# A change to a kernel

A Trainium2 kernel in raw Bass. Each change is traced through the code before it is run; then its result is given, and at the end why.

## The kernel

This version passes the check below. Parts that the changes do not touch are left out, as marked.

~~~python
from contextlib import ExitStack
import concourse.bass as bass
from concourse import mybir
F32 = mybir.dt.float32
BF16 = mybir.dt.bfloat16
I32 = mybir.dt.int32
ALU = mybir.AluOpType
ACT = mybir.ActivationFunctionType
AX = mybir.AxisListType
P = 128
EPS = 1e-5
class Step:
    TURN = 1
    def __init__(self, turns, plus):
        self.turns, self.plus = turns, plus
        self.place = plus % self.TURN
        self.turn = turns + plus // self.TURN if plus >= self.TURN else turns
        self.n = turns * self.TURN + plus
    def __add__(self, k):
        return type(self)(self.turns, self.plus + k)
class Batch(Step):
    TURN = 2
class Tile(Step):
    TURN = 4
def bcast(ap, axis, n):
    ap = ap.unsqueeze(axis)
    shape = list(ap.shape)
    shape[axis] = n
    return ap.to_broadcast(shape)
def adaln_mamba_moe(nc, x, gamma, beta, W_in, W_inT, conv_w, conv_b, W_outT, A, AT, BmT, Cm,
                    w1, b1, w2, b2, wr, br, cT, wmod, out):
    B, L, D = x.shape
    T = B * L
    DI = W_outT.shape[0]
    NS = A.shape[0]
    E, _, FF = w1.shape
    KD = D // P
    KC = DI // P
    KF = FF // P
    JT = L // P
    NT = T // P
    CH = P // NS
    NC = L // CH
    LEVELS = NC.bit_length() - 1
    TAPS = conv_w.shape[2]
    SLOTS = (T - E) // P + E
    NM = wmod.shape[1] // D
    GB = (NM - 1) * D
    WE = KD * FF
    FAR = 2 * T
    table = nc.dram_tensor("token_rows", [T, 3 * D], F32).ap()
    mod_dram = nc.dram_tensor("mod_rows", [B, NM * D], F32).ap()
    gb_dram = nc.dram_tensor("gb_rows", [B, D], F32).ap()
    bias_dram = nc.dram_tensor("bias_parts", [3, E * (FF + D)], BF16).ap()
    ctx = ExitStack()
    with ctx:
        def sb(name, shape, dt=F32):
            return ctx.enter_context(nc.sbuf_tensor(name, shape, dt))
        def sem(name):
            return ctx.enter_context(nc.semaphore(name))
# ... lines 61 to 63 left out
        w_out = proj[:, 2048:3072].rearrange("p (k n) -> p k n", k=KC)
# ... lines 65 to 67 left out
        mod_post = mods[:, 1024:2560].rearrange("p (b v d) -> p b v d", b=2, v=3)
        h_sb = mods[:, 2560:3584].rearrange("p (j d) -> p j d", j=JT)
        xn_sb = mods[:, 3584:4608].rearrange("p (j d) -> p j d", j=JT)
        xh = sb("xh", [P, 2, JT, D])
        trans = sb("trans", [P, 2 * KD * L])
        xnT = trans[:, 0:1024].rearrange("p (k t) -> p k t", k=KD)
        h2T = trans[:, 1024:2048].rearrange("p (k t) -> p k t", k=KD)
        y_sb = sb("y_sb", [P, KC, L])
        rec = sb("rec", [P, JT, 2 * D])
        g_in = sb("g_in", [P, KD, NS])
        own_row = sb("own_row", [P, CH])
        ident = sb("ident", [P, P])
# ... lines 80 to 84 left out
        gb_col = cols[:, 0:4].rearrange("p (v k) -> p v k", v=2)
# ... lines 86 to 90 left out
        stat = sb("stat", [P, 2, JT, 6])
        stat_c = sb("stat_c", [P, JT, 6])
        mr = sb("mr", [P, 3, 2, JT])
        tmp = sb("tmp", [P, 4, JT])
        const4 = sb("const4", [P, 5, JT])
        half4, inv4, quart4, eps4, mhalf4 = (const4[:, i, :] for i in range(5))
        lt_tok = sb("lt_tok", [P, P], BF16)
        lt_et = sb("lt_et", [P, 2, 2 * P], BF16)
        ones_bf = sb("ones_bf", [P, P], BF16)
# ... lines 100 to 107 left out
        v_sb = experts[0:NS, E - 1, DI:DI + L]
# ... lines 109 to 115 left out
        NB = E * (FF + D) // P
# ... lines 117 to 143 left out
        bias = proj[0:3, :].bitcast(BF16)
# ... lines 145 to 151 left out
        banks = [ctx.enter_context(nc.psum_tensor(f"bank{i}", [P, 512], F32)) for i in range(8)]
        ROT, ROTN = 2, 4
        OUT0 = 6
        rot = [banks[ROT + i][:, :] for i in range(ROTN)]
        state_ps = banks[1]
        ld_w, ld_small, ld_wmod = sem("ld_w"), sem("ld_small"), sem("ld_wmod")
        ld_x = [sem(f"ld_x{i}") for i in range(2)]
# ... lines 159 to 165 left out
        stats_x, stats_h, stats_p = sem("stats_x"), sem("stats_h"), sem("stats_p")
        norm_x, norm_h, norm_p = sem("norm_x"), sem("norm_h"), sem("norm_p")
        h_done, xn_done, xh_done = sem("h_done"), sem("xn_done"), sem("xh_done")
        xn_trans, xnT_done = sem("xn_trans"), sem("xnT_done")
        v_ps, v_done, loc_ps = sem("v_ps"), sem("v_done"), sem("loc_ps")
# ... lines 171 to 174 left out
        so_ps, t_done, y_done = sem("so_ps"), sem("t_done"), sem("y_done")
        op_ps, op_read, x1_done, h2_done = sem("op_ps"), sem("op_read"), sem("x1_done"), sem("h2_done")
        h2_trans, h2T_done, lg_ps, lg_done = (sem("h2_trans"), sem("h2T_done"), sem("lg_ps"),
                                              sem("lg_done"))
# ... lines 179 to 186 left out
        def batches(eng, step):
            step(Batch(0, 0), first=True, last=False)
            with eng.Fori(0, B // 2 - 1) as r:
                step(Batch(r, 1), first=False, last=False)
                step(Batch(r, 2), first=False, last=False)
            step(Batch(B // 2 - 1, 1), first=False, last=True)
        def tiles(eng, step):
            turns = (SLOTS - 1) // Tile.TURN
            with eng.Fori(0, turns) as r:
                for p in range(1, Tile.TURN + 1):
                    step(Tile(r, 0) + p)
            for k in range(turns * Tile.TURN + 1, SLOTS):
                step(Tile(0, 0) + k)
        def is_last(k):
            return isinstance(k.n, int) and k.n == SLOTS - 1
        FIRST_TILE, LAST_TILE = Tile(0, 0), Tile(0, 0) + (SLOTS - 1)
        def hold(eng, s, value):
            eng.wait_ge(s, value)
            eng.sem_inc(held, 1)
        AHEAD = 1
        def start_ahead(eng, *sems):
            for s in sems:
                eng.sem_inc(s, AHEAD)
        MOD_READY = 15
        BIAS_READY = 20
        POWERS_READY = 35
        N_CONST = 23
        NORM = 10
        HOT_READY, DIFF_READY, CNTB_READY, LO_READY, INDEX_READY = 5, 8, 11, 32, 40
        SCAN = LEVELS + 4
        block = ctx.enter_context(nc.Block())
        @block.sync
        def _(sp):
            x_v = x.rearrange("b (j p) d -> b p j d", p=P)
            start_ahead(sp, st_rec)
            def load_in(b):
                sp.dma_start(x_sb[:, b.place], x_v[b.n]).then_inc(ld_x[b.place], 16)
            def load_mod_in(b):
                sp.dma_start(mod_in[:, b.place].rearrange("p v d -> p (v d)"),
                             mod_dram[b.n, 0:2 * D].partition_broadcast(P)).then_inc(ld_x[b.place], 16)
            def load_mod_post(b):
                sp.dma_start(mod_post[:, b.place].rearrange("p v d -> p (v d)"),
                             mod_dram[b.n, 2 * D:GB].partition_broadcast(P)).then_inc(ld_mp[b.place], 16)
            def store_rows(b):
                sp.wait_ge(h2_done, 2 * JT * b.n + 2 * JT)
                sp.dma_start(table.rearrange("(b j p) n -> b p j n", p=P, j=JT)[b.n, :, :, 0:2 * D],
                             rec[:, :, :]).then_inc(st_rec, 16)
# ... lines 234 to 267 left out
            def step(i, first, last):
                if first:
                    return
                if not last:
                    sp.wait_ge(xh_done, 2 * i.n)
                    load_in(i + 1)
                    load_mod_in(i + 1)
                store_rows(i + -1)
                if not last:
                    load_mod_post(i + 1)
            batches(sp, step)
            store_rows(Batch(B // 2 - 1, 1))
            sp.wait_ge(y_done, KC * B)
            sp.wait_ge(so_ps, KC * B)
            for e in (E - 2, E - 1):
                sp.dma_start(experts[:, e, 0:WE].rearrange("p (k n) -> p k n", k=KD),
                             w1[e].rearrange("(k p) n -> p k n", p=P)).then_inc(ld_ex[e], 16)
                sp.dma_start(experts[:, e, WE:].rearrange("p (k n) -> p k n", k=KF),
                             w2[e].rearrange("(k p) n -> p k n", p=P)).then_inc(ld_ex[e], 16)
            sp.wait_ge(op_ps, JT * B)
            sp.wait_ge(st_bias, 16)
            sp.dma_start(bias[:, 0:E * (FF + D)], bias_dram).then_inc(ld_bias, 16)
        @block.scalar
        def _(act):
            start_ahead(act, hid_done, hidT_a)
            for e in range(E - 2):
                act.dma_start(experts[:, e, 0:WE].rearrange("p (k n) -> p k n", k=KD),
                              w1[e].rearrange("(k p) n -> p k n", p=P)).then_inc(ld_ex[e], 16)
                act.dma_start(experts[:, e, WE:].rearrange("p (k n) -> p k n", k=KF),
                              w2[e].rearrange("(k p) n -> p k n", p=P)).then_inc(ld_ex[e], 16)
            act.wait_ge(ld_wmod, 32)
            act.activation(silc[:, 1], silc[:, 0], ACT.Sigmoid).then_inc(su_a, 1)
            act.wait_ge(ld_small, 16 * 12)
            def trans_out(b):
                for k in range(KD):
                    act.wait_ge(xn_trans, KD * b.n + k + 1)
                    act.activation(xnT[:, k, :], banks[k][:, :], ACT.Identity, bias=gb_col[:, 1, k:k + 1],
                                   scale=gb_col[:, 0, k:k + 1]).then_inc(xnT_done, 1)
            def v_out(b):
                act.wait_ge(v_ps, b.n + 1)
                act.activation(v_sb, banks[0][0:NS, :], ACT.Copy).then_inc(v_done, 1)
            def h2_out(b):
                for k in range(KD):
                    act.wait_ge(h2_trans, AHEAD + KD * b.n + k + 1)
                    act.activation(h2T[:, k, :], banks[k][:, :], ACT.Copy).then_inc(h2T_done, 1)
            def step(i, first, last):
                trans_out(i)
                v_out(i)
                for j in range(KC):
                    if not first:
                        act.wait_ge(y_done, KC * (i + -1).n + j + 1)
                    act.wait_ge(xz_ps, 2 * KC * i.n + j + 1)
                    act.activation(zg[:, j, :], rot[j], ACT.Sigmoid).then_inc(zg_done, 1)
                for j in range(KC):
                    act.wait_ge(xz_ps, 2 * KC * i.n + KC + j + 1)
                    act.activation(conv[:, j, :], rot[j], ACT.Identity, bias=cb[:, j:j + 1],
                                   scale=cw[:, j, TAPS - 1:TAPS]).then_inc(tap0_done, 1)
                for j in range(KC):
                    act.wait_ge(conv_done, 3 * KC * i.n + 3 * j + 3)
                    act.activation(conv[:, j, :], conv[:, j, :], ACT.Silu).then_inc(silu_done, 1)
                if not first:
                    h2_out(i + -1)
            batches(act, step)
            h2_out(Batch(B // 2 - 1, 1))
            act.wait_ge(ro_d, DIFF_READY)
            act.activation(r_gate, r_dif, ACT.Sigmoid).then_inc(ro_a, 1)
            def gelu(k):
                for h in range(2):
                    if not k is FIRST_TILE:
                        act.wait_ge(t2_ps, AHEAD + 2 * (k + -1).n)
                    act.wait_ge(f1_ps, 2 * k.n + h + 1)
                    act.activation(hid[:, k.place % 2, 512 * h:512 * h + 512], banks[1 + 2 * (k.place % 2) + h][:, :],
                                   ACT.Gelu).then_inc(hid_done, 1)
            def hidT_low(k):
                act.wait_ge(t2_ps, AHEAD + 2 * k.n + 1)
                act.activation(hidT[:, 0:4, :].rearrange("p i t -> p (i t)"), banks[5][:, :],
                               ACT.Copy).then_inc(hidT_a, 1)
            gelu(FIRST_TILE)
            def tile(k):
                hidT_low(k + -1)
                gelu(k)
# ... lines 349 to 351 left out
        def _(pool):
            made = [0]
            def const(ins):
                made[0] += 1
                ins.then_inc(cst, 1)
                pool.wait_ge(cst, made[0])
# ... lines 358 to 360 left out
                                     base=-NS * (CH - 1), pattern=[[NS, CH]], channel_multiplier=1))
            const(pool.affine_select(out=own_row[:, :], in_=own_row[:, :], compare_op=ALU.is_ge, fill=0.0,
                                     base=NS * CH - 1, pattern=[[-NS, CH]], channel_multiplier=-1))
            for i, v in enumerate((0.5, 1.0 / D, 0.25, EPS, -0.5)):
                const(pool.memset(const4[:, i, :], v))
            const(pool.memset(ident[:, :], 0.0))
            const(pool.affine_select(out=ident[:, :], in_=ident[:, :], compare_op=ALU.not_equal, fill=1.0,
# ... lines 368 to 381 left out
                                allow_small_or_imprecise_dtypes=True))
            const(pool.memset(r_e[:, 0, E:E + 1], float(T)))
            assert made[0] == N_CONST
            def norm(b, st, out, ready, sem):
                me, qe, mo, qo = (st[:, :, c] for c in (1, 2, 4, 5))
                s, d, q, v = (tmp[:, c, :] for c in range(4))
                steps = [0]
                def op(o, a, b_, f):
                    steps[0] += 1
                    pool.tensor_tensor(o, a, b_, f).then_inc(sem, 1)
                def so_far():
                    pool.wait_ge(sem, NORM * b.n + steps[0])
                pool.wait_ge(ready, JT * b.n + JT)
                op(s, me, mo, ALU.add)
                op(d, me, mo, ALU.subtract)
                op(q, qe, qo, ALU.add)
                so_far()
                op(out[:, 0, :], s, half4, ALU.mult)
                op(d, d, d, ALU.mult)
                op(q, q, inv4, ALU.mult)
                so_far()
                op(d, d, quart4, ALU.mult)
                op(q, q, eps4, ALU.add)
                so_far()
                op(v, d, q, ALU.add)
                so_far()
                op(out[:, 1, :], v, mhalf4, ALU.pow)
                so_far()
                assert steps[0] == NORM
            def norms_in(b):
                norm(b, stat[:, 0], mr[:, 0], stats_x, norm_x)
                norm(b, stat[:, 1], mr[:, 1], stats_h, norm_h)
            def residual(b, first):
                pool.wait_ge(ld_mp[b.place], 16 * (b.turn + 1))
                pool.wait_ge(h_done, 2 * JT * b.n + 2 * JT)
                if not first:
                    pool.wait_ge(x1_done, (b + -1).n)
                pool.tensor_tensor(xh[:, b.place], h_sb, bcast(mod_post[:, b.place, 0, :], 1, JT),
                                   ALU.mult).then_inc(xh_done, 1)
                pool.wait_ge(xh_done, 2 * b.n + 1)
                pool.tensor_tensor(xh[:, b.place], xh[:, b.place], x_sb[:, b.place],
                                   ALU.add).then_inc(xh_done, 1)
            norms_in(Batch(0, 0))
            residual(Batch(0, 0), True)
            def step(i, first, last):
                if not last:
                    norms_in(i + 1)
                if not first:
                    norm(i + -1, stat_c, mr[:, 2], stats_p, norm_p)
                pool.wait_ge(op_ps, JT * i.n)
                for j in range(KC):
                    pool.wait_ge(zg_done, KC * i.n + j + 1)
                    pool.wait_ge(t_done, KC * i.n + j + 1)
                    pool.tensor_tensor(y_sb[:, j, :], conv[:, j, :], zg[:, j, :],
                                       ALU.mult).then_inc(y_done, 1)
                if not last:
                    residual(i + 1, first)
            batches(pool, step)
            norm(Batch(B // 2 - 1, 1), stat_c, mr[:, 2], stats_p, norm_p)
            pool.wait_ge(st_rec, AHEAD + 16 * B)
            pool.wait_ge(st_mod, 16 * (2 + B))
            pool.wait_ge(ro_d, INDEX_READY)
            def gather(k):
                pool.tensor_copy(idx_k[:, k.place, :],
                                 idx_i[:, :, bass.ds(k.n, 1)].rearrange("p v o -> p (v o)")).then_inc(idx_done, 1)
                hold(pool, idx_done, k.n + 1)
                pool.indirect_dma_start(
                    out=rows[:, k.place, :], out_offset=None, in_=table,
                    in_offset=bass.IndirectOffsetOnAxis(ap=idx_k[:, k.place, 0:1], axis=0)).then_inc(got[k.place], 16)
            def scatter(k):
                hold(pool, res_done, AHEAD + k.n + 1)
                pool.indirect_dma_start(
                    out=out.rearrange("b l d -> (b l) d"),
                    out_offset=bass.IndirectOffsetOnAxis(ap=idx_k[:, k.place, 1:2], axis=0),
                    in_=res[:, k.place, :], in_offset=None,
                    bounds_check=T - 1, oob_is_err=False).then_inc(put[k.place], 16)
            def turn(k):
                scatter(k)
                hold(pool, put[k.place], 16 * (k.turn + 1))
                gather(k + Tile.TURN)
# ... lines 462 to 474 left out
        def _(dve):
            chained = [0]
            def link(ins, s=su_d):
                chained[0] += 1
                ins.then_inc(s, 1)
                dve.wait_ge(s, chained[0])
# ... lines 481 to 517 left out
            def stats_in(b):
                dve.wait_ge(ld_x[b.place], 32 * (b.turn + 1))
                for j in range(JT):
                    dve.bn_stats(stat[:, 0, j, :], x_sb[:, b.place, j, :]).then_inc(stats_x, 1)
            def modulate(b):
                dve.wait_ge(xh_done, 2 * b.n)
                dve.wait_ge(norm_x, NORM * (b.n + 1))
                for j in range(JT):
                    dve.scalar_tensor_tensor(h_sb[:, j, :], x_sb[:, b.place, j, :], mr[:, 0, 0, j:j + 1],
                                             mod_in[:, b.place, 1, :], ALU.subtract, ALU.mult).then_inc(h_done, 1)
                for j in range(JT):
                    dve.wait_ge(h_done, 2 * JT * b.n + j + 1)
                    dve.scalar_tensor_tensor(h_sb[:, j, :], h_sb[:, j, :], mr[:, 0, 1, j:j + 1],
                                             mod_in[:, b.place, 0, :], ALU.mult, ALU.add).then_inc(h_done, 1)
                for j in range(JT):
                    dve.wait_ge(h_done, 2 * JT * b.n + JT + j + 1)
                    dve.bn_stats(stat[:, 1, j, :], h_sb[:, j, :]).then_inc(stats_h, 1)
            def normalize(b):
                dve.wait_ge(xn_trans, KD * b.n)
                dve.wait_ge(norm_h, NORM * (b.n + 1))
                for j in range(JT):
                    dve.tensor_scalar(xn_sb[:, j, :], h_sb[:, j, :], mr[:, 1, 0, j:j + 1],
                                      mr[:, 1, 1, j:j + 1], ALU.subtract, ALU.mult).then_inc(xn_done, 1)
            def taps(i, j):
                dve.wait_ge(tap0_done, KC * i.n + j + 1)
                for d in range(1, TAPS):
                    if d > 1:
                        dve.wait_ge(conv_done, 3 * KC * i.n + 3 * j + d - 1)
                    dve.scalar_tensor_tensor(conv[:, j, d:], rot[j][:, 0:L - d],
                                             cw[:, j, TAPS - 1 - d:TAPS - d], conv[:, j, d:],
                                             ALU.mult, ALU.add).then_inc(conv_done, 1)
            def chunk_states(i):
                dve.wait_ge(so_ps, KC * i.n)
                dve.wait_ge(loc_ps, i.n + 1)
                dve.tensor_copy(l_state[:, :], state_ps[:, 0:NC]).then_inc(scan_done, 1)
                dve.tensor_copy(e_state[:, :], state_ps[0:NS, 0:NC]).then_inc(scan_done, 1)
            def double(i, lv):
                m = 1 << lv
                dve.wait_ge(scan_ps, (LEVELS + 1) * i.n + lv + 1)
                dve.tensor_tensor(e_state[:, m:], e_state[:, m:], state_ps[0:NS, NC:2 * NC - m],
                                  ALU.add).then_inc(scan_done, 1)
            def all_states(i):
                dve.wait_ge(scan_ps, (LEVELS + 1) * (i.n + 1))
                dve.tensor_tensor(l_state[:, 1:], l_state[:, 1:], state_ps[:, 2 * NC:3 * NC - 1],
                                  ALU.add).then_inc(scan_done, 1)
                dve.wait_ge(scan_done, SCAN * i.n + LEVELS + 3)
                dve.tensor_tensor(spread.rearrange("p (c t) -> p c t", t=CH), bcast(l_state[:, :], 2, CH),
                                  bcast(own_row[:, :], 1, NC), ALU.mult).then_inc(scan_done, 1)
            def add_states(i, j):
                dve.wait_ge(silu_done, KC * i.n + j + 1)
                dve.wait_ge(so_ps, KC * i.n + j + 1)
                dve.tensor_tensor(conv[:, j, :], conv[:, j, :], rot[j], ALU.add).then_inc(t_done, 1)
            def residual_out(b):
                dve.wait_ge(st_rec, AHEAD + 16 * b.n)
                dve.wait_ge(h2_trans, AHEAD + KD * b.n)
                for j in range(JT):
                    dve.wait_ge(op_ps, JT * b.n + j + 1)
                    dve.tensor_tensor(rec[:, j, D:], banks[OUT0 + j % 2][:, 0:D], mod_post[:, b.place, 0, :],
                                      ALU.mult).then_inc(op_read, 1)
                dve.wait_ge(xh_done, 2 * b.n + 2)
                dve.wait_ge(op_read, JT * b.n + JT)
                dve.tensor_tensor(rec[:, :, D:], rec[:, :, D:], xh[:, b.place], ALU.add).then_inc(x1_done, 1)
                dve.wait_ge(x1_done, b.n + 1)
                for j in range(JT):
                    dve.bn_stats(stat_c[:, j, :], rec[:, j, D:]).then_inc(stats_p, 1)
            def modulate_out(b):
                dve.wait_ge(norm_p, NORM * (b.n + 1))
                for j in range(JT):
                    dve.scalar_tensor_tensor(rec[:, j, 0:D], rec[:, j, D:], mr[:, 2, 0, j:j + 1],
                                             mod_post[:, b.place, 2, :], ALU.subtract, ALU.mult).then_inc(h2_done, 1)
                for j in range(JT):
                    dve.wait_ge(h2_done, 2 * JT * b.n + j + 1)
                    dve.scalar_tensor_tensor(rec[:, j, 0:D], rec[:, j, 0:D], mr[:, 2, 1, j:j + 1],
                                             mod_post[:, b.place, 1, :], ALU.mult, ALU.add).then_inc(h2_done, 1)
            def keep_logits(b):
                dve.wait_ge(lg_ps, b.n + 1)
                dve.tensor_tensor(logits[:, bass.ds(b.n * JT, JT), :],
                                  banks[OUT0][:, 0:JT * E].rearrange("p (j e) -> p j e", j=JT),
                                  bcast(br_sb[:, :], 1, JT), ALU.add).then_inc(lg_done, 1)
            stats_in(Batch(0, 0))
            modulate(Batch(0, 0))
            normalize(Batch(0, 0))
            dve.wait_ge(st_bias, 16)
            def step(i, first, last):
                chunk_states(i)
                if not last:
                    stats_in(i + 1)
                double(i, 0)
                if not last:
                    modulate(i + 1)
                double(i, 1)
                taps(i, 0)
                double(i, 2)
                taps(i, 1)
                double(i, 3)
                if not last:
                    normalize(i + 1)
                double(i, 4)
                taps(i, 2)
                double(i, 5)
                taps(i, 3)
                all_states(i)
                if not first:
                    residual_out(i + -1)
                add_states(i, 0)
                add_states(i, 1)
                if not first:
                    modulate_out(i + -1)
                add_states(i, 2)
                add_states(i, 3)
                if not first:
                    keep_logits(i + -1)
            batches(dve, step)
# ... lines 631 to 634 left out
            def route(ins):
                link(ins, ro_d)
# ... lines 637 to 696 left out
            def hT_out(k):
                dve.wait_ge(t1_ps, k.n + 1)
                dve.tensor_copy(hT[:, k.place % 2].rearrange("p k t -> p (k t)"), banks[0][:, 0:D]).then_inc(hT_done, 1)
            def hidT_high(k):
                dve.wait_ge(t2_ps, AHEAD + 2 * k.n + 2)
                dve.tensor_copy(hidT[:, 4:8, :].rearrange("p i t -> p (i t)"), banks[6][:, :]).then_inc(hidT_d, 1)
            def finish(k):
                dve.wait_ge(f2_ps, k.n + 1)
                dve.scalar_tensor_tensor(res[:, k.place, :], banks[7][:, 0:D], inv[:, 1, bass.ds(k.n, 1)],
                                         rows[:, k.place, 2 * D:], ALU.mult, ALU.mult).then_inc(gated, 1)
                dve.wait_ge(gated, AHEAD + k.n + 1)
                dve.tensor_tensor(res[:, k.place, :], res[:, k.place, :], rows[:, k.place, D:2 * D],
                                  ALU.add).then_inc(res_done, 1)
            hT_out(FIRST_TILE)
            hT_out(FIRST_TILE + 1)
            def tile(k):
                hidT_high(k + -1)
                if not is_last(k):
                    hT_out(k + 1)
                finish(k + -1)
# ... lines 717 to 720 left out
        def _(pe):
# ... lines 722 to 741 left out
            for lv in range(1, LEVELS):
                pe.wait_ge(su_d, BIAS_READY + CH + 1 + lv)
                pe.matmul(banks[4][0:NS, 0:NS], dbl[:, lv - 1, 1], dbl[:, lv - 1, 0], start=True, stop=True)
                pe.matmul(banks[4][0:NS, NS:2 * NS], dbl[:, lv - 1, 0], dbl[:, lv - 1, 1],
                          start=True, stop=True).then_inc(su_p, 1)
            pe.wait_ge(su_d, POWERS_READY)
            pe.wait_ge(ld_w, 32)
            pe.wait_ge(ld_cm, 16 * CH)
            pe.wait_ge(cst, N_CONST)
            def xn_transpose(b):
                for k in range(KD):
                    for j in range(JT):
                        if k == 0:
                            pe.wait_ge(xn_done, JT * b.n + j + 1)
                        tr = pe.transpose(banks[k][:, j * P:(j + 1) * P], xn_sb[:, j, k * P:(k + 1) * P], ident[:, :])
                    tr.then_inc(xn_trans, 1)
            def state_inputs(b):
                pe.wait_ge(xnT_done, KD * (b.n + 1))
                for k in range(KD):
                    mm = pe.matmul(banks[0][0:NS, :], g_in[:, k, :], xnT[:, k, :], start=(k == 0), stop=(k == KD - 1))
                mm.then_inc(v_ps, 1)
            def local_states(b):
                pe.wait_ge(v_done, b.n + 1)
                for s in range(CH):
                    mm = pe.matmul(state_ps[:, 0:NC], powers[:, 0, (s + 1) * NS:(s + 1) * NS + P], v_sb[:, s::CH],
                                   start=(s == 0), stop=(s == CH - 1))
                mm.then_inc(loc_ps, 1)
            def project(b, j, is_x):
                c = j * P + (0 if is_x else DI)
                for k in range(KD):
                    mm = pe.matmul(rot[j], w_in[:, k, c:c + P], xnT[:, k, :], start=(k == 0), stop=(k == KD - 1))
                mm.then_inc(xz_ps, 1)
            def double(i, lv):
                m = 1 << lv
                hold(pe, scan_done, SCAN * i.n + 2 + lv)
                pe.matmul(state_ps[0:NS, NC:2 * NC - m], dbl[:, lv, 0], e_state[:, 0:NC - m],
                          start=True, stop=True).then_inc(scan_ps, 1)
            def carry_states(i):
                pe.wait_ge(scan_done, SCAN * i.n + 2 + LEVELS)
                pe.matmul(state_ps[:, 2 * NC:3 * NC - 1], powers[:, 0, 0:CH * NS], e_state[:, 0:NC - 1],
                          start=True, stop=True).then_inc(scan_ps, 1)
            def state_out(i, j):
                if j == 0:
                    pe.wait_ge(scan_done, SCAN * (i.n + 1))
                pe.wait_ge(conv_done, 3 * KC * i.n + 3 * j + 3)
                pe.matmul(rot[j], cm_t[:, j * P:(j + 1) * P], spread, start=True, stop=True).then_inc(so_ps, 1)
            def project_out(b, j):
                if j == 0:
                    pe.wait_ge(y_done, KC * (b.n + 1))
                    pe.wait_ge(lg_done, AHEAD + b.n)
                if j >= 2:
                    pe.wait_ge(op_read, JT * b.n + j - 1)
                for k in range(KC):
                    mm = pe.matmul(banks[OUT0 + j % 2][:, 0:D], y_sb[:, k, j * P:(j + 1) * P], w_out[:, k, :],
                                   start=(k == 0), stop=(k == KC - 1))
                mm.then_inc(op_ps, 1)
            def router(b):
                pe.wait_ge(h2_done, 2 * JT * (b.n + 1))
                for k in range(KD):
                    for j in range(JT):
                        tr = pe.transpose(banks[k][:, j * P:(j + 1) * P], rec[:, j, k * P:(k + 1) * P], ident[:, :])
                    tr.then_inc(h2_trans, 1)
                pe.wait_ge(h2T_done, KD * (b.n + 1))
                for j in range(JT):
                    for k in range(KD):
                        mm = pe.matmul(banks[OUT0][:, j * E:(j + 1) * E], h2T[:, k, j * P:(j + 1) * P], wr_sb[:, k, :],
                                       start=(k == 0), stop=(k == KD - 1))
                mm.then_inc(lg_ps, 1)
            def step(i, first, last):
                xn_transpose(i)
                state_inputs(i)
                for j in range(KC):
                    if not first:
                        pe.wait_ge(t_done, KC * (i + -1).n + j + 1)
                    project(i, j, False)
                    if j == 0:
                        local_states(i)
                    if j == 1:
                        double(i, 0)
                double(i, 1)
                for j in range(KC):
                    pe.wait_ge(zg_done, KC * i.n + j + 1)
                    project(i, j, True)
                    if j >= 1:
                        double(i, j + 1)
                for j in range(JT):
                    if not first:
                        project_out(i + -1, j)
                    if j == 1:
                        double(i, 5)
                        carry_states(i)
                for j in range(KC):
                    state_out(i, j)
                if not first:
                    router(i + -1)
            batches(pe, step)
            for j in range(JT):
                project_out(Batch(B // 2 - 1, 1), j)
            router(Batch(B // 2 - 1, 1))
            pe.wait_ge(ro_d, HOT_READY)
            for c in range(2):
                mm = pe.matmul(banks[2][:, c:c + 1], onehot[:, c * P:(c + 1) * P], ones_bf[:, 0:1], start=True, stop=True)
            mm.then_inc(ro_p, 1)
            pe.wait_ge(ro_d, CNTB_READY)
            for c in range(2):
# ... lines 847 to 862 left out
            def expert(k):
                return pe.value_load(ek[0:1, bass.ds(k.n, 1)], min_val=0, max_val=E - 1)
            def turn_in(k):
                if k is not FIRST_TILE:
                    pe.wait_ge(hT_done, k.n)
                pe.wait_ge(got[k.place], 16 * (k.turn + 1))
                for c in range(KD):
                    tr = pe.transpose(banks[0][:, c * P:(c + 1) * P], rows[:, k.place, c * P:(c + 1) * P], ident[:, :])
                tr.then_inc(t1_ps, 1)
# ... lines 872 to 885 left out
            def turn_hidden(k):
                hold(pe, hid_done, AHEAD + 2 * (k.n + 1))
                for i in range(KF):
                    if i % 4 == 0:
                        pe.wait_ge(hidT_a if i == 0 else hidT_d, AHEAD + k.n)
                    tr = pe.transpose(banks[5 + i // 4][:, (i % 4) * P:(i % 4 + 1) * P],
                                      hid[:, k.place % 2, i * P:(i + 1) * P], ident[:, :])
                    if i % 4 == 3:
                        tr.then_inc(t2_ps, 1)
            def down(k):
                e = expert(k)
                hold(pe, gated, AHEAD + k.n)
                hold(pe, hidT_d, AHEAD + k.n + 1)
                pe.wait_ge(hidT_a, AHEAD + k.n + 1)
                w = experts[:, bass.ds(e, 1), :].rearrange("p o n -> p (o n)")
                bw = bias2[:, bass.ds(e, 1), :].rearrange("p o n -> p (o n)")
                for i in range(KF):
                    pe.matmul(banks[7][:, 0:D], hidT[:, i, :], w[:, WE + i * D:WE + (i + 1) * D],
                              start=(i == 0), stop=False)
                pe.matmul(banks[7][:, 0:D], ones_bf[0:3, :], bw, start=False, stop=True).then_inc(f2_ps, 1)
# ... lines 906 to 908 left out
            def tile(k):
                turn_hidden(k + -1)
                if not is_last(k):
                    turn_in(k + 1)
                up(k)
                down(k + -1)
# ... lines 915 to 917 left out
_INS = ['x', 'ln_gamma', 'ln_beta', 'W_in', 'W_inT', 'conv_w', 'conv_b', 'W_outT', 'A', 'AT', 'BmT', 'Cm',
        'w1', 'b1', 'w2', 'b2', 'wr', 'br', 'cT', 'wmod']
_OUTS = [((8, 512, 256), 'float32')]
def kernel(**inputs):
# ... lines 922 to 934 left out
    for name in _INS:
        a = _np.ascontiguousarray(given[name])
        arrays[f"in_{name}_dram"] = a
        args.append(nc.dram_tensor(f"in_{name}_dram", a.shape, _mybir.dt.from_np(a.dtype), kind="ExternalInput").ap())
    for i, (shape, dtype) in enumerate(_OUTS):
        dt = _mybir.dt.from_np(_np.dtype(dtype))
        args.append(nc.dram_tensor(f"out_{i}_dram", shape, dt, kind="ExternalOutput").ap())
# ... lines 942 to 945 left out
~~~

## The check

Each version is built for the chip and then run in the instruction-level simulator with its race detector on. The run must end, and the outputs must be finite and agree with the reference within bounds. A version can fail by a data race, a semaphore race, a deadlock, NaN or inf, wrong values, a read of memory that it has not written, or a refusal by the build. The simulator fills memory that was never written with NaN and refuses most reads of bytes that still belong to an earlier tile.

## Change 1, to the kernel above

~~~diff
--- before.py
+++ after.py
@@ -91,9 +91,10 @@
         stat = sb("stat", [P, 2, JT, 6])
         stat_c = sb("stat_c", [P, JT, 6])
         mr = sb("mr", [P, 3, 2, JT])
+        shift_h = sb("shift_h", [P, 2, JT])
         tmp = sb("tmp", [P, 4, JT])
-        const4 = sb("const4", [P, 5, JT])
-        half4, inv4, quart4, eps4, mhalf4 = (const4[:, i, :] for i in range(5))
+        const4 = sb("const4", [P, 6, JT])
+        half4, inv4, quart4, eps4, mhalf4, zero4 = (const4[:, i, :] for i in range(6))
         lt_tok = sb("lt_tok", [P, P], BF16)
         lt_et = sb("lt_et", [P, 2, 2 * P], BF16)
         ones_bf = sb("ones_bf", [P, P], BF16)
@@ -152,6 +153,7 @@
         banks = [ctx.enter_context(nc.psum_tensor(f"bank{i}", [P, 512], F32)) for i in range(8)]
         ROT, ROTN = 2, 4
         OUT0 = 6
+        XN = (0, 7)
         rot = [banks[ROT + i][:, :] for i in range(ROTN)]
         state_ps = banks[1]
         ld_w, ld_small, ld_wmod = sem("ld_w"), sem("ld_small"), sem("ld_wmod")
@@ -210,8 +212,9 @@
         MOD_READY = 15
         BIAS_READY = 20
         POWERS_READY = 35
-        N_CONST = 23
+        N_CONST = 24
         NORM = 10
+        NORM_H = NORM + 2
         HOT_READY, DIFF_READY, CNTB_READY, LO_READY, INDEX_READY = 5, 8, 11, 32, 40
         SCAN = LEVELS + 4
         block = ctx.enter_context(nc.Block())
@@ -301,17 +304,25 @@
             def trans_out(b):
                 for k in range(KD):
                     act.wait_ge(xn_trans, KD * b.n + k + 1)
-                    act.activation(xnT[:, k, :], banks[k][:, :], ACT.Identity, bias=gb_col[:, 1, k:k + 1],
+                    act.activation(xnT[:, k, :], banks[XN[k]][:, :], ACT.Identity, bias=gb_col[:, 1, k:k + 1],
                                    scale=gb_col[:, 0, k:k + 1]).then_inc(xnT_done, 1)
             def v_out(b):
                 act.wait_ge(v_ps, b.n + 1)
-                act.activation(v_sb, banks[0][0:NS, :], ACT.Copy).then_inc(v_done, 1)
+                act.activation(v_sb, banks[XN[1]][0:NS, :], ACT.Copy).then_inc(v_done, 1)
             def h2_out(b):
                 for k in range(KD):
                     act.wait_ge(h2_trans, AHEAD + KD * b.n + k + 1)
                     act.activation(h2T[:, k, :], banks[k][:, :], ACT.Copy).then_inc(h2T_done, 1)
+            def normalize(b, first):
+                if not first:
+                    act.wait_ge(xn_trans, KD * b.n)
+                act.wait_ge(norm_h, NORM_H * (b.n + 1))
+                for j in range(JT):
+                    act.activation(xn_sb[:, j, :], h_sb[:, j, :], ACT.Identity, bias=shift_h[:, 1, j:j + 1],
+                                   scale=mr[:, 1, 1, j:j + 1]).then_inc(xn_done, 1)
+            normalize(Batch(0, 0), True)
+            trans_out(Batch(0, 0))
             def step(i, first, last):
-                trans_out(i)
                 v_out(i)
                 for j in range(KC):
                     if not first:
@@ -322,9 +333,13 @@
                     act.wait_ge(xz_ps, 2 * KC * i.n + KC + j + 1)
                     act.activation(conv[:, j, :], rot[j], ACT.Identity, bias=cb[:, j:j + 1],
                                    scale=cw[:, j, TAPS - 1:TAPS]).then_inc(tap0_done, 1)
+                if not last:
+                    normalize(i + 1, False)
                 for j in range(KC):
                     act.wait_ge(conv_done, 3 * KC * i.n + 3 * j + 3)
                     act.activation(conv[:, j, :], conv[:, j, :], ACT.Silu).then_inc(silu_done, 1)
+                if not last:
+                    trans_out(i + 1)
                 if not first:
                     h2_out(i + -1)
             batches(act, step)
@@ -361,7 +376,7 @@
                                      base=-NS * (CH - 1), pattern=[[NS, CH]], channel_multiplier=1))
             const(pool.affine_select(out=own_row[:, :], in_=own_row[:, :], compare_op=ALU.is_ge, fill=0.0,
                                      base=NS * CH - 1, pattern=[[-NS, CH]], channel_multiplier=-1))
-            for i, v in enumerate((0.5, 1.0 / D, 0.25, EPS, -0.5)):
+            for i, v in enumerate((0.5, 1.0 / D, 0.25, EPS, -0.5, 0.0)):
                 const(pool.memset(const4[:, i, :], v))
             const(pool.memset(ident[:, :], 0.0))
             const(pool.affine_select(out=ident[:, :], in_=ident[:, :], compare_op=ALU.not_equal, fill=1.0,
@@ -382,7 +397,7 @@
                                 allow_small_or_imprecise_dtypes=True))
             const(pool.memset(r_e[:, 0, E:E + 1], float(T)))
             assert made[0] == N_CONST
-            def norm(b, st, out, ready, sem):
+            def norm(b, st, out, ready, sem, total=NORM):
                 me, qe, mo, qo = (st[:, :, c] for c in (1, 2, 4, 5))
                 s, d, q, v = (tmp[:, c, :] for c in range(4))
                 steps = [0]
@@ -390,7 +405,7 @@
                     steps[0] += 1
                     pool.tensor_tensor(o, a, b_, f).then_inc(sem, 1)
                 def so_far():
-                    pool.wait_ge(sem, NORM * b.n + steps[0])
+                    pool.wait_ge(sem, total * b.n + steps[0])
                 pool.wait_ge(ready, JT * b.n + JT)
                 op(s, me, mo, ALU.add)
                 op(d, me, mo, ALU.subtract)
@@ -407,10 +422,15 @@
                 so_far()
                 op(out[:, 1, :], v, mhalf4, ALU.pow)
                 so_far()
-                assert steps[0] == NORM
+                if total == NORM_H:
+                    op(shift_h[:, 0, :], out[:, 0, :], out[:, 1, :], ALU.mult)
+                    so_far()
+                    op(shift_h[:, 1, :], zero4, shift_h[:, 0, :], ALU.subtract)
+                    so_far()
+                assert steps[0] == total
             def norms_in(b):
                 norm(b, stat[:, 0], mr[:, 0], stats_x, norm_x)
-                norm(b, stat[:, 1], mr[:, 1], stats_h, norm_h)
+                norm(b, stat[:, 1], mr[:, 1], stats_h, norm_h, NORM_H)
             def residual(b, first):
                 pool.wait_ge(ld_mp[b.place], 16 * (b.turn + 1))
                 pool.wait_ge(h_done, 2 * JT * b.n + 2 * JT)
@@ -428,14 +448,15 @@
                     norms_in(i + 1)
                 if not first:
                     norm(i + -1, stat_c, mr[:, 2], stats_p, norm_p)
-                pool.wait_ge(op_ps, JT * i.n)
+                if not last:
+                    residual(i + 1, first)
+                if not first:
+                    pool.wait_ge(op_ps, 2 * i.n)
                 for j in range(KC):
                     pool.wait_ge(zg_done, KC * i.n + j + 1)
                     pool.wait_ge(t_done, KC * i.n + j + 1)
                     pool.tensor_tensor(y_sb[:, j, :], conv[:, j, :], zg[:, j, :],
                                        ALU.mult).then_inc(y_done, 1)
-                if not last:
-                    residual(i + 1, first)
             batches(pool, step)
             norm(Batch(B // 2 - 1, 1), stat_c, mr[:, 2], stats_p, norm_p)
             pool.wait_ge(st_rec, AHEAD + 16 * B)
@@ -521,6 +542,7 @@
                     dve.bn_stats(stat[:, 0, j, :], x_sb[:, b.place, j, :]).then_inc(stats_x, 1)
             def modulate(b):
                 dve.wait_ge(xh_done, 2 * b.n)
+                dve.wait_ge(xn_done, JT * b.n)
                 dve.wait_ge(norm_x, NORM * (b.n + 1))
                 for j in range(JT):
                     dve.scalar_tensor_tensor(h_sb[:, j, :], x_sb[:, b.place, j, :], mr[:, 0, 0, j:j + 1],
@@ -532,12 +554,6 @@
                 for j in range(JT):
                     dve.wait_ge(h_done, 2 * JT * b.n + JT + j + 1)
                     dve.bn_stats(stat[:, 1, j, :], h_sb[:, j, :]).then_inc(stats_h, 1)
-            def normalize(b):
-                dve.wait_ge(xn_trans, KD * b.n)
-                dve.wait_ge(norm_h, NORM * (b.n + 1))
-                for j in range(JT):
-                    dve.tensor_scalar(xn_sb[:, j, :], h_sb[:, j, :], mr[:, 1, 0, j:j + 1],
-                                      mr[:, 1, 1, j:j + 1], ALU.subtract, ALU.mult).then_inc(xn_done, 1)
             def taps(i, j):
                 dve.wait_ge(tap0_done, KC * i.n + j + 1)
                 for d in range(1, TAPS):
@@ -570,12 +586,12 @@
             def residual_out(b):
                 dve.wait_ge(st_rec, AHEAD + 16 * b.n)
                 dve.wait_ge(h2_trans, AHEAD + KD * b.n)
-                for j in range(JT):
-                    dve.wait_ge(op_ps, JT * b.n + j + 1)
-                    dve.tensor_tensor(rec[:, j, D:], banks[OUT0 + j % 2][:, 0:D], mod_post[:, b.place, 0, :],
-                                      ALU.mult).then_inc(op_read, 1)
+                for h in range(2):
+                    dve.wait_ge(op_ps, 2 * b.n + h + 1)
+                    dve.tensor_tensor(rec[:, 2 * h:2 * h + 2, D:], banks[OUT0 + h][:, :].rearrange("p (j d) -> p j d", j=2),
+                                      bcast(mod_post[:, b.place, 0, :], 1, 2), ALU.mult).then_inc(op_read, 1)
                 dve.wait_ge(xh_done, 2 * b.n + 2)
-                dve.wait_ge(op_read, JT * b.n + JT)
+                dve.wait_ge(op_read, 2 * b.n + 2)
                 dve.tensor_tensor(rec[:, :, D:], rec[:, :, D:], xh[:, b.place], ALU.add).then_inc(x1_done, 1)
                 dve.wait_ge(x1_done, b.n + 1)
                 for j in range(JT):
@@ -596,7 +612,6 @@
                                   bcast(br_sb[:, :], 1, JT), ALU.add).then_inc(lg_done, 1)
             stats_in(Batch(0, 0))
             modulate(Batch(0, 0))
-            normalize(Batch(0, 0))
             dve.wait_ge(st_bias, 16)
             def step(i, first, last):
                 chunk_states(i)
@@ -606,25 +621,21 @@
                 if not last:
                     modulate(i + 1)
                 double(i, 1)
+                if not first:
+                    residual_out(i + -1)
                 taps(i, 0)
                 double(i, 2)
                 taps(i, 1)
                 double(i, 3)
-                if not last:
-                    normalize(i + 1)
+                taps(i, 2)
                 double(i, 4)
-                taps(i, 2)
+                taps(i, 3)
                 double(i, 5)
-                taps(i, 3)
                 all_states(i)
                 if not first:
-                    residual_out(i + -1)
-                add_states(i, 0)
-                add_states(i, 1)
-                if not first:
                     modulate_out(i + -1)
-                add_states(i, 2)
-                add_states(i, 3)
+                for j in range(KC):
+                    add_states(i, j)
                 if not first:
                     keep_logits(i + -1)
             batches(dve, step)
@@ -748,17 +759,18 @@
             pe.wait_ge(ld_w, 32)
             pe.wait_ge(ld_cm, 16 * CH)
             pe.wait_ge(cst, N_CONST)
-            def xn_transpose(b):
-                for k in range(KD):
+            def xn_transpose(b, k, first):
+                    if k == 1 and not first:
+                        pe.wait_ge(op_read, 2 * (b + -1).n)
                     for j in range(JT):
                         if k == 0:
                             pe.wait_ge(xn_done, JT * b.n + j + 1)
-                        tr = pe.transpose(banks[k][:, j * P:(j + 1) * P], xn_sb[:, j, k * P:(k + 1) * P], ident[:, :])
+                        tr = pe.transpose(banks[XN[k]][:, j * P:(j + 1) * P], xn_sb[:, j, k * P:(k + 1) * P], ident[:, :])
                     tr.then_inc(xn_trans, 1)
             def state_inputs(b):
                 pe.wait_ge(xnT_done, KD * (b.n + 1))
                 for k in range(KD):
-                    mm = pe.matmul(banks[0][0:NS, :], g_in[:, k, :], xnT[:, k, :], start=(k == 0), stop=(k == KD - 1))
+                    mm = pe.matmul(banks[XN[1]][0:NS, :], g_in[:, k, :], xnT[:, k, :], start=(k == 0), stop=(k == KD - 1))
                 mm.then_inc(v_ps, 1)
             def local_states(b):
                 pe.wait_ge(v_done, b.n + 1)
@@ -785,31 +797,32 @@
                     pe.wait_ge(scan_done, SCAN * (i.n + 1))
                 pe.wait_ge(conv_done, 3 * KC * i.n + 3 * j + 3)
                 pe.matmul(rot[j], cm_t[:, j * P:(j + 1) * P], spread, start=True, stop=True).then_inc(so_ps, 1)
-            def project_out(b, j):
-                if j == 0:
-                    pe.wait_ge(y_done, KC * (b.n + 1))
-                    pe.wait_ge(lg_done, AHEAD + b.n)
-                if j >= 2:
-                    pe.wait_ge(op_read, JT * b.n + j - 1)
-                for k in range(KC):
-                    mm = pe.matmul(banks[OUT0 + j % 2][:, 0:D], y_sb[:, k, j * P:(j + 1) * P], w_out[:, k, :],
-                                   start=(k == 0), stop=(k == KC - 1))
-                mm.then_inc(op_ps, 1)
-            def router(b):
+            def project_out(b):
+                pe.wait_ge(y_done, KC * (b.n + 1))
+                pe.wait_ge(lg_done, AHEAD + b.n)
+                for j in range(JT):
+                    for k in range(KC):
+                        mm = pe.matmul(banks[OUT0 + j // 2][:, (j % 2) * D:(j % 2 + 1) * D],
+                                       y_sb[:, k, j * P:(j + 1) * P], w_out[:, k, :], start=(k == 0), stop=(k == KC - 1))
+                    if j % 2 == 1:
+                        mm.then_inc(op_ps, 1)
+            def h2_transpose(b):
                 pe.wait_ge(h2_done, 2 * JT * (b.n + 1))
                 for k in range(KD):
                     for j in range(JT):
                         tr = pe.transpose(banks[k][:, j * P:(j + 1) * P], rec[:, j, k * P:(k + 1) * P], ident[:, :])
                     tr.then_inc(h2_trans, 1)
+            def router(b):
                 pe.wait_ge(h2T_done, KD * (b.n + 1))
                 for j in range(JT):
                     for k in range(KD):
                         mm = pe.matmul(banks[OUT0][:, j * E:(j + 1) * E], h2T[:, k, j * P:(j + 1) * P], wr_sb[:, k, :],
                                        start=(k == 0), stop=(k == KD - 1))
                 mm.then_inc(lg_ps, 1)
+            for k in range(KD):
+                xn_transpose(Batch(0, 0), k, True)
+            state_inputs(Batch(0, 0))
             def step(i, first, last):
-                xn_transpose(i)
-                state_inputs(i)
                 for j in range(KC):
                     if not first:
                         pe.wait_ge(t_done, KC * (i + -1).n + j + 1)
@@ -819,24 +832,29 @@
                     if j == 1:
                         double(i, 0)
                 double(i, 1)
+                if not first:
+                    project_out(i + -1)
                 for j in range(KC):
                     pe.wait_ge(zg_done, KC * i.n + j + 1)
                     project(i, j, True)
                     if j >= 1:
                         double(i, j + 1)
-                for j in range(JT):
-                    if not first:
-                        project_out(i + -1, j)
-                    if j == 1:
-                        double(i, 5)
-                        carry_states(i)
+                if not last:
+                    xn_transpose(i + 1, 0, first)
+                double(i, 5)
+                if not last:
+                    xn_transpose(i + 1, 1, first)
+                carry_states(i)
                 for j in range(KC):
                     state_out(i, j)
+                if not last:
+                    state_inputs(i + 1)
                 if not first:
+                    h2_transpose(i + -1)
                     router(i + -1)
             batches(pe, step)
-            for j in range(JT):
-                project_out(Batch(B // 2 - 1, 1), j)
+            project_out(Batch(B // 2 - 1, 1))
+            h2_transpose(Batch(B // 2 - 1, 1))
             router(Batch(B // 2 - 1, 1))
             pe.wait_ge(ro_d, HOT_READY)
             for c in range(2):
~~~

### Trace

1. The diff, in order.
   - `shift_h` is added, `const4` grows to 6 rows with `zero4`, and `XN = (0, 7)` names transpose banks.
   - `N_CONST` becomes 24, and `NORM_H = NORM + 2`.
   - ACT: `trans_out` reads banks 0 and 7, `v_out` reads bank 7, `normalize` arrives from DVE, and `trans_out(i + 1)` runs one batch ahead.
   - Pool: `norm` takes `total`, two `shift_h` ops are added, `residual(i + 1)` moves ahead of the y loop, and the y guard becomes `op_ps >= 2 * i.n`.
   - DVE: `modulate` waits on `xn_done`; `residual_out` reads banks 6 and 7 in two halves, counts `op_read` in twos and moves ahead of `taps`; `modulate_out` precedes all `add_states`.
   - PE: `xn_transpose` is split by k, `project_out` packs two j per bank and increments `op_ps` twice per batch, `router` is split, and `state_inputs` runs one batch ahead.

2. Constants. The memset loop gains one value, so 23 becomes 24, and each `const` waits on `cst`. `zero4` and the rest exist before any norm. Counts agree.

3. Norm steps. The listed ops are 3+3+2+1+1 = 10, plus 2 for `NORM_H` = 12, which matches the assert. Each dependent op follows `so_far()` at `total * b.n + steps[0]`. For batch 1 the first value is 12+3 = 15. The formula h·rstd + (0 − mean·rstd) equals the old (h − mean)·rstd. ACT takes `[P,1]` scale and bias from SBUF, the form the Trainium skill gives for ACTIVATE.

4. Could Pool overwrite `shift_h` or `mr[:, 1]` while ACT still reads? Pool's `norm_h` work for batch b needs `stats_h` for b, which DVE gives after `dve.wait_ge(xn_done, JT * b.n)`; batch 2 needs 8, meaning both earlier normalizes ended. The same wait protects `h_sb`. It also protects `stat[:, 1]`, since ACT raised `xn_done` only after `norm_h`. `xn_sb` is protected by `act.wait_ge(xn_trans, KD * b.n)`.

5. Bank 0. `xn_transpose(i + 1, 0)` writes it in step i. For i = 0, `trans_out(0)` is finished, because `state_inputs(Batch(0, 0))` waited `xnT_done >= 2`. Later, `h2_transpose(i - 1)` follows `state_inputs(i + 1)`, which waits for `trans_out(i + 1)`, and `router` waits for `h2T_done` before the next step. Bank 0 is ordered on every trip. As `state_ps`, bank 1 is last read in `all_states`, and `state_out` j = 0 waits `SCAN * (i.n + 1)`.

6. Bank 7. `v_out(i)` reads it; `local_states(i)` waits `v_done >= i + 1` before `project_out(i - 1)` writes bank 7. `xn_transpose(i + 1, 1)` waits `op_read >= 2 * i.n`; `residual_out(i - 1)` raises it to exactly that (i = 1: 2). In step 0, `first` skips the wait and no `project_out` has run, while `v_done` was already awaited. Closed.

7. Packed accumulation in banks 6 and 7. On PE the four k matmuls of j = 0 come before j = 1's `start=True` in columns 256 to 511, and MATMULs complete in program order. By the Trainium skill's page on PSUM, `first_mm` clears bits over the bank but not data, and no group is resumed after another starts. Values survive. One DVE instruction then reads one bank of 512 fp32, with a single PSUM input.

8. `xnT` reuse. `trans_out(i + 1)` waits on `xn_trans`, incremented by transposes that come after all `project(i, ...)` on PE. The TensorE page says MATMULs complete in program order, so those reads have ended.

9. Does moving `residual(i + 1)` ahead of y close a cycle? It waits on `ld_mp` for i + 1, which SP issues after `store_rows(i - 1)` needs `h2_done >= 8i`. `modulate_out(i - 1)` gives that before `add_states(i)`, using `norm_p` that Pool computed earlier in the same step. It also waits `x1_done >= i`, from `residual_out(i - 1)`, which precedes `taps`. `project_out(i - 1)` feeds that, needing `y_done` of the preceding step. No cycle: y(i) is not needed by any of these. ACT's `normalize(i + 1)` needs `norms_in(i + 1)`, the first item of Pool's step, and DVE's `modulate(i + 1)`, which needs `residual(i)` from the preceding step.

10. `y_sb` reuse. Pool waits `op_ps >= 2 * i.n`, and `project_out` for batches 0 to i − 1 gives 2i. For i = 1 that is 2, for i = 7 it is 14. The Pool and DVE consumers were rescaled: `op_ps >= 2 * b.n + h + 1`, and `op_read >= 2 * b.n + 2`.

11. Are all waiters on `op_ps` rescaled? The producer is now `if j % 2 == 1: mm.then_inc(op_ps, 1)` with j in 0..3, so 2 per batch. With output shape (8, 512, 256), B = 8, L = 512 and JT = 512 // 128 = 4. Eight calls (seven in steps 1 to 7, one after the loop) end at 16.
    The sync block still has `sp.wait_ge(op_ps, JT * B)`, which is 32, and no hunk touches it. In the old code four increments per batch made exactly 32. The printed code has no other increment of `op_ps`, nor does the diff add one.

12. What hangs on that line. SP stops there after its expert loads. Behind it is `sp.dma_start(bias[:, 0:E * (FF + D)], bias_dram).then_inc(ld_bias, 16)`, never issued. The waiter on `ld_bias` is left out, but SP's own block cannot end, because nothing can lift 16 to 32. That alone leaves the run stuck.

13. Remaining places. `lg_done >= AHEAD + b.n` protects bank 6: `keep_logits(b - 1)` ran at the end of the preceding step. `xh` reuse waits `x1_done`. `load_in(i + 1)` still waits on the residual of i − 1. `v_sb` is loaded over only after `y_done` and `so_ps` reach 32, both still incremented 4 per batch.

14. Weighing. The banks, the norm counts and the reordered residual all close. One fault is certain on every schedule: SP asks `op_ps` for 32 where the new `project_out` supplies 16. No race found comes before it, so the forecast is a run that proceeds through the batches and then stops with SP waiting for ever.

Verdict before the run: it deadlocks (chance of passing: 2 in 100).

### Result

The version deadlocked.

~~~text
DeadlockException: Deadlock detected!
simulate(): machine quiescent with 9 timeline(s) still parked — deadlock:
  The program has branches, so an instruction said to be still to come may never run.
  Core 0: SP is stuck at I-179 (EventSemaphore, just before kernel.py:292): op_ps (Sem148) is 16 and must be >= 32. Everything found on this core that adds to it has run; PE I-2844 (Matmult, kernel.py:805) is the last in program order.
  Core 0: DVE is stuck at I-2114 (TensorCopy, kernel.py:710): t1_ps (Sem169) is 0 and must be >= 1. PE I-2918 (Matmult, kernel.py:888) would add 1, but comes 2 instructions after I-2916, where PE is stuck; 6 more instructions would add to it.
  Core 0: PE is stuck at I-2916 (EventSemaphore, just before kernel.py:888): ld_bias (Sem119) is 0 and must be >= 16. SP I-180 (DMACopy, kernel.py:292) would add 16, but comes 1 instruction after I-179, where SP is stuck.
  Core 0: ACT is stuck at I-495 (Activation, kernel.py:354): f1_ps (Sem171) is 0 and must be >= 1. PE I-2953 (Matmult, kernel.py:902) would add 1, but comes 14 instructions after I-2916, where PE is stuck; 13 more instructions would add to it.
  Core 0: PL is stuck at I-1110 (EventSemaphore, just before kernel.py:474): res_done (Sem178) is 1 and must be >= 2. DVE I-2147 (TensorTensor, kernel.py:719) would add 1, but comes 12 instructions after I-2114, 
~~~

## Trying a fix

Steps 11 and 12 found this fault: SP parked at I-179 with `op_ps` 16, needing 32, and PE parked for `ld_bias` behind unissued I-180. The repair must give SP's guard the new total, `2 * B`; the other printed `op_ps` waits already count in twos.

~~~diff
--- before.py
+++ after.py
@@ -288,5 +288,5 @@
                 sp.dma_start(experts[:, e, WE:].rearrange("p (k n) -> p k n", k=KF),
                              w2[e].rearrange("(k p) n -> p k n", p=P)).then_inc(ld_ex[e], 16)
-            sp.wait_ge(op_ps, JT * B)
+            sp.wait_ge(op_ps, 2 * B)
             sp.wait_ge(st_bias, 16)
             sp.dma_start(bias[:, 0:E * (FF + D)], bias_dram).then_inc(ld_bias, 16)
~~~

With B = 8 the guard becomes 16, the value already reached, and it still means that the last `project_out` has read `w_out` before the bias load overwrites `proj`. SP then issues I-180 and PE can leave I-2916. The remaining risk is the expert phase, which the failed run barely entered, and the values, which it never compared. The batch phase had run to its end without a reported race, so a pass is likely. Chance of passing: 92 in 100.

The patched version passed the check.

The pass confirms that 16 was the right total for SP and that no second fault that the check catches lay behind it: the expert phase ran and the outputs agreed, in the simulator only, since the patched version was not run on a chip. The patch cures the fault. It adds no order beyond what the bias load needs and gives up no part of the change; no other printed wait on `op_ps` needs mending. That the load reaches as far as `w_out` rests on the size of `E` and on the declaration of `proj`, which are not printed.

## Why change 1 failed

The rule is plain arithmetic from the code: a wait for at least a count ends only if the increments add up to at least that count. Before the change, `project_out` incremented once for each of four j, so the same SP line was met at 4 × 8 = 32 and kept the bias load behind the last reads of `w_out`.

A chip would hang too: the arithmetic holds on every schedule, and the Trainium skill's page on debugging hangs names unsatisfiable semaphore waits as a usual cause (not run).

The trace in hindsight. The forecast before the run was right. Step 11 decided it, by recounting the producer against the untouched wait, and step 12 followed it to the unissued bias load. Step 12 left the waiter on `ld_bias` open because its line is left out; the message names it as a PE wait. Step 13's `lg_done` check leans on an initial increment that is not printed. The message bears out step 14's picture that the batches run through first, since all `op_ps` producers had run. The patched version's pass supports the closings on banks 0, 6 and 7, the norm counts and the moved residual for the simulator only.

To carry over. When a change alters how often a semaphore is incremented, list every wait on that semaphore on every engine, including one-time waits after the loop, and recompute each total from the new count.
